# Attention score matmuls moved from zero-padded full-height contractions to two 64-row halves of the PE array, with the query operand, its loads, the causal-mask constant and the row-maximum chunk order reworked to match

A Trainium2 kernel in raw Bass, reviewed for correctness before it was run.

## The reference

~~~python
import numpy as np
import jax
import jax.numpy as jnp
def _softmax(x, axis=-1):
    return jax.nn.softmax(x, axis=axis)
def _gelu(x):
    return jax.nn.gelu(x, approximate=True)
def _silu(x):
    return jax.nn.silu(x)
def _sigmoid(x):
    return jax.nn.sigmoid(x)
def _layernorm(x, axis=-1, eps=1e-05):
    m = jnp.mean(x, axis=axis, keepdims=True)
    v = jnp.var(x, axis=axis, keepdims=True)
    return (x - m) / jnp.sqrt(v + eps)
def _scatter_add(tgt, idx, src, axis=0):
    return tgt.at[idx].add(src)
def _segment_sum(src, seg, n):
    return jax.ops.segment_sum(src, seg, n)
kernel_name = 'mk_prb_d1_jaxref_r8_92d24f'
def setup_inputs(seed: int=0):
    np.random.seed(seed)
    _w = jnp.asarray
    def _L0_attn_setup():
        import math
        import jax, jax.numpy as jnp
        import numpy as np
        L, D, H, F = (4, 128, 16, 512)
        HD = D // H
        EPS = 1e-05
        def get_alibi_slopes(num_heads):
            closest = 2 ** math.floor(math.log2(num_heads))
            base = 2 ** (-2 ** (-(math.log2(closest) - 3)))
            slopes = base ** np.arange(1, closest + 1)
            if closest != num_heads:
                extra_base = 2 ** (-2 ** (-(math.log2(2 * closest) - 3)))
                extra = extra_base ** np.arange(1, 2 * (num_heads - closest) + 1, 2)
                slopes = np.concatenate([slopes, extra])
            return jnp.asarray(slopes, dtype=jnp.float32)
        def build_mask(num_heads, T):
            pos = jnp.arange(T)
            dist = pos[None, :] - pos[:, None]
            alibi = get_alibi_slopes(num_heads)[:, None, None] * dist[None]
            causal = jnp.where(dist > 0, -jnp.inf, 0.0).astype(jnp.float32)
            return causal[None] + alibi
        def layer_norm(x, w, b):
            mu = jnp.mean(x, axis=-1, keepdims=True)
            var = jnp.mean(jnp.square(x - mu), axis=-1, keepdims=True)
            return (x - mu) * jax.lax.rsqrt(var + EPS) * w + b
        def mha(x, mask, Wi, bi, Wo, bo):
            B, T, _ = x.shape
            qkv = x @ Wi.T + bi
            q, k, v = jnp.split(qkv, 3, axis=-1)
            q = q.reshape(B, T, H, HD).transpose(0, 2, 1, 3)
            k = k.reshape(B, T, H, HD).transpose(0, 2, 1, 3)
            v = v.reshape(B, T, H, HD).transpose(0, 2, 1, 3)
            scores = jnp.einsum('bhqd,bhkd->bhqk', q, k) / math.sqrt(HD)
            scores = scores + mask[None]
            attn = jax.nn.softmax(scores, axis=-1)
            out = jnp.einsum('bhqk,bhkd->bhqd', attn, v)
            out = out.transpose(0, 2, 1, 3).reshape(B, T, D)
            return out @ Wo.T + bo
        key = jax.random.key(seed)
        ks = jax.random.split(key, 13)
        s = 0.02
        inp = {'x': jax.random.normal(ks[0], (2, 256, D), dtype=jnp.float32), 'in_proj_w': jax.random.normal(ks[1], (L, 3 * D, D), dtype=jnp.float32) * s, 'in_proj_b': jnp.zeros((L, 3 * D), dtype=jnp.float32), 'out_proj_w': jax.random.normal(ks[2], (L, D, D), dtype=jnp.float32) * s, 'out_proj_b': jnp.zeros((L, D), dtype=jnp.float32), 'ffn1_w': jax.random.normal(ks[3], (L, F, D), dtype=jnp.float32) * s, 'ffn1_b': jnp.zeros((L, F), dtype=jnp.float32), 'ffn2_w': jax.random.normal(ks[4], (L, D, F), dtype=jnp.float32) * s, 'ffn2_b': jnp.zeros((L, D), dtype=jnp.float32), 'ln1_w': jnp.ones((L, D), dtype=jnp.float32), 'ln1_b': jnp.zeros((L, D), dtype=jnp.float32), 'ln2_w': jnp.ones((L, D), dtype=jnp.float32), 'ln2_b': jnp.zeros((L, D), dtype=jnp.float32), 'final_w': jnp.ones((D,), dtype=jnp.float32), 'final_b': jnp.zeros((D,), dtype=jnp.float32)}
        return inp
    _L0_attn_in = _L0_attn_setup()
    def _L0_ffn_setup():
        import jax, jax.numpy as jnp
        import numpy as np
        D_MODEL = 128
        D_FF = 512
        NUM_EXPERTS = 8
        TOP_K = 2
        B, S = (4, 512)
        key = jax.random.key(seed)
        ks = jax.random.split(key, 7)
        s_dm = 1.0 / np.sqrt(D_MODEL)
        s_ff = 1.0 / np.sqrt(D_FF)
        return {'x': jax.random.normal(ks[0], (B, S, D_MODEL), jnp.float32), 'router_w': jax.random.normal(ks[1], (D_MODEL, NUM_EXPERTS), jnp.float32) * s_dm, 'router_b': jnp.zeros((NUM_EXPERTS,), jnp.float32), 'w1': jax.random.normal(ks[2], (NUM_EXPERTS, D_MODEL, D_FF), jnp.float32) * s_dm, 'b1': jnp.zeros((NUM_EXPERTS, D_FF), jnp.float32), 'w2': jax.random.normal(ks[3], (NUM_EXPERTS, D_FF, D_MODEL), jnp.float32) * s_ff, 'b2': jnp.zeros((NUM_EXPERTS, D_MODEL), jnp.float32)}
    _L0_ffn_in = _L0_ffn_setup()
    _d = {'L0_attn_x': _L0_attn_in['x'], 'L0_attn_in_proj_w': _L0_attn_in['in_proj_w'], 'L0_attn_in_proj_b': _L0_attn_in['in_proj_b'], 'L0_attn_out_proj_w': _L0_attn_in['out_proj_w'], 'L0_attn_out_proj_b': _L0_attn_in['out_proj_b'], 'L0_attn_ffn1_w': _L0_attn_in['ffn1_w'], 'L0_attn_ffn1_b': _L0_attn_in['ffn1_b'], 'L0_attn_ffn2_w': _L0_attn_in['ffn2_w'], 'L0_attn_ffn2_b': _L0_attn_in['ffn2_b'], 'L0_attn_ln1_w': _L0_attn_in['ln1_w'], 'L0_attn_ln1_b': _L0_attn_in['ln1_b'], 'L0_attn_ln2_w': _L0_attn_in['ln2_w'], 'L0_attn_ln2_b': _L0_attn_in['ln2_b'], 'L0_attn_final_w': _L0_attn_in['final_w'], 'L0_attn_final_b': _L0_attn_in['final_b'], 'L0_ffn_router_w': _L0_ffn_in['router_w'], 'L0_ffn_router_b': _L0_ffn_in['router_b'], 'L0_ffn_w1': _L0_ffn_in['w1'], 'L0_ffn_b1': _L0_ffn_in['b1'], 'L0_ffn_w2': _L0_ffn_in['w2'], 'L0_ffn_b2': _L0_ffn_in['b2']}
    _x0 = _d['L0_attn_x']
    _d['L0_attn_x'] = jax.random.normal(jax.random.fold_in(jax.random.key(seed), 1), (2, 1024, 128), dtype=_x0.dtype)
    del _x0
    return _d
def reference(L0_attn_x, L0_attn_in_proj_w, L0_attn_in_proj_b, L0_attn_out_proj_w, L0_attn_out_proj_b, L0_attn_ffn1_w, L0_attn_ffn1_b, L0_attn_ffn2_w, L0_attn_ffn2_b, L0_attn_ln1_w, L0_attn_ln1_b, L0_attn_ln2_w, L0_attn_ln2_b, L0_attn_final_w, L0_attn_final_b, L0_ffn_router_w, L0_ffn_router_b, L0_ffn_w1, L0_ffn_b1, L0_ffn_w2, L0_ffn_b2):
    def _L0_attn_ref(x, in_proj_w, in_proj_b, out_proj_w, out_proj_b, ffn1_w, ffn1_b, ffn2_w, ffn2_b, ln1_w, ln1_b, ln2_w, ln2_b, final_w, final_b):
        import math
        import jax, jax.numpy as jnp
        import numpy as np
        L, D, H, F = (4, 128, 16, 512)
        HD = D // H
        EPS = 1e-05
        def get_alibi_slopes(num_heads):
            closest = 2 ** math.floor(math.log2(num_heads))
            base = 2 ** (-2 ** (-(math.log2(closest) - 3)))
            slopes = base ** np.arange(1, closest + 1)
            if closest != num_heads:
                extra_base = 2 ** (-2 ** (-(math.log2(2 * closest) - 3)))
                extra = extra_base ** np.arange(1, 2 * (num_heads - closest) + 1, 2)
                slopes = np.concatenate([slopes, extra])
            return jnp.asarray(slopes, dtype=jnp.float32)
        def build_mask(num_heads, T):
            pos = jnp.arange(T)
            dist = pos[None, :] - pos[:, None]
            alibi = get_alibi_slopes(num_heads)[:, None, None] * dist[None]
            causal = jnp.where(dist > 0, -jnp.inf, 0.0).astype(jnp.float32)
            return causal[None] + alibi
        def layer_norm(x, w, b):
            mu = jnp.mean(x, axis=-1, keepdims=True)
            var = jnp.mean(jnp.square(x - mu), axis=-1, keepdims=True)
            return (x - mu) * jax.lax.rsqrt(var + EPS) * w + b
        def mha(x, mask, Wi, bi, Wo, bo):
            B, T, _ = x.shape
            qkv = x @ Wi.T + bi
            q, k, v = jnp.split(qkv, 3, axis=-1)
            q = q.reshape(B, T, H, HD).transpose(0, 2, 1, 3)
            k = k.reshape(B, T, H, HD).transpose(0, 2, 1, 3)
            v = v.reshape(B, T, H, HD).transpose(0, 2, 1, 3)
            scores = jnp.einsum('bhqd,bhkd->bhqk', q, k) / math.sqrt(HD)
            scores = scores + mask[None]
            attn = jax.nn.softmax(scores, axis=-1)
            out = jnp.einsum('bhqk,bhkd->bhqd', attn, v)
            out = out.transpose(0, 2, 1, 3).reshape(B, T, D)
            return out @ Wo.T + bo
        T = x.shape[1]
        mask = build_mask(H, T)
        for i in range(L):
            xn = layer_norm(x, ln1_w[i], ln1_b[i])
            x = x + mha(xn, mask, in_proj_w[i], in_proj_b[i], out_proj_w[i], out_proj_b[i])
            xn = layer_norm(x, ln2_w[i], ln2_b[i])
            h = jax.nn.gelu(xn @ ffn1_w[i].T + ffn1_b[i], approximate=False)
            x = x + (h @ ffn2_w[i].T + ffn2_b[i])
        return layer_norm(x, final_w, final_b)
    def _L0_ffn_ref(x, router_w, router_b, w1, b1, w2, b2):
        import jax, jax.numpy as jnp
        import numpy as np
        D_MODEL = 128
        D_FF = 512
        NUM_EXPERTS = 8
        TOP_K = 2
        B, S = (4, 512)
        Bx, Sx, D = x.shape
        xf = x.reshape(-1, D)
        logits = xf @ router_w + router_b
        top_w, sel = jax.lax.top_k(logits, TOP_K)
        gates = jax.nn.softmax(top_w, axis=-1)
        def body(i, acc):
            h = jax.nn.gelu(xf @ w1[i] + b1[i], approximate=False)
            out_i = h @ w2[i] + b2[i]
            gate_i = jnp.sum(gates * (sel == i), axis=-1, keepdims=True)
            return acc + out_i * gate_i
        out = jax.lax.fori_loop(0, NUM_EXPERTS, body, jnp.zeros_like(xf))
        return out.reshape(Bx, Sx, D)
    x = L0_attn_x
    xn = _layernorm(x, axis=-1)
    x = x + _L0_attn_ref(xn, L0_attn_in_proj_w, L0_attn_in_proj_b, L0_attn_out_proj_w, L0_attn_out_proj_b, L0_attn_ffn1_w, L0_attn_ffn1_b, L0_attn_ffn2_w, L0_attn_ffn2_b, L0_attn_ln1_w, L0_attn_ln1_b, L0_attn_ln2_w, L0_attn_ln2_b, L0_attn_final_w, L0_attn_final_b) + _L0_ffn_ref(xn, L0_ffn_router_w, L0_ffn_router_b, L0_ffn_w1, L0_ffn_b1, L0_ffn_w2, L0_ffn_b2)
    return x
_drawn_inputs = setup_inputs
def setup_inputs(seed=0):
    import zlib
    import numpy as np
    out = dict(_drawn_inputs(seed))
    spreads = {'L0_attn_in_proj_b': (0.0, 0.353),
     'L0_attn_out_proj_b': (0.0, 0.1),
     'L0_attn_ffn1_b': (0.0, 0.323),
     'L0_attn_ffn2_b': (0.0, 0.1),
     'L0_attn_ln1_w': (1.0, 0.6),
     'L0_attn_ln1_b': (0.0, 0.8),
     'L0_attn_ln2_w': (1.0, 0.6),
     'L0_attn_ln2_b': (0.0, 0.8),
     'L0_attn_final_w': (1.0, 0.2),
     'L0_attn_final_b': (0.0, 0.1),
     'L0_ffn_router_b': (0.0, 0.1),
     'L0_ffn_b1': (0.0, 0.329),
     'L0_ffn_b2': (0.0, 0.1)}
    factors = {'L0_attn_in_proj_w': 3.297}
    for name, (base, spread) in spreads.items():
        noise = np.random.default_rng([zlib.crc32(name.encode()), seed]).standard_normal(out[name].shape)
        drawn = base * np.exp(spread * noise) if base else spread * noise
        out[name] = jnp.asarray(drawn.astype(out[name].dtype))
    for name, factor in factors.items():
        out[name] = (out[name] * factor).astype(out[name].dtype)
    return out
~~~

## The kernel before

This version passed the check below.

Parts that the change does not touch are left out, as marked.

~~~python
from contextlib import ExitStack
import concourse.bass as bass
from concourse import mybir
F32 = mybir.dt.float32
BF16 = mybir.dt.bfloat16
U32 = mybir.dt.uint32
ALU = mybir.AluOpType
ACT = mybir.ActivationFunctionType
AXX = mybir.AxisListType.X
ds = bass.ds
B, T, D, L, H, F, E = 2, 1024, 128, 4, 16, 512, 8
P = 128
HD = D // H
NT = B * T // P
TB = T // P
G = 4
UN = B * H // G
FT = F // P
ROWS = 64
EPS = 1e-5
QSCALE = float(HD) ** -0.5
Q_PARTS = ((slice(0, 3),), (slice(3, 5),), (slice(5, 6),))
K_PARTS = ((slice(0, 1), slice(4, 6)), (slice(1, 4, 2),), (slice(2, 3),))
P1_CHUNKS = [(i, h, c, 512 * c, min(512, P * (i + 1) - 512 * c))
             for i in range(TB) for h in range(G) for c in range(1 + i // 4)]
P1N = len(P1_CHUNKS)
P1L = G * TB // 2
P2_JOBS = [(qh, kt, max(512 * qh, P * kt), 512 * (qh + 1) - max(512 * qh, P * kt))
           for qh, tiles in ((0, (0, 1, 2, 3)), (1, (4, 5, 6, 7, 0, 1, 2, 3))) for kt in tiles]
JOBN = len(P2_JOBS)
DIAG = [kt >= 4 * qh for qh, kt, _, _ in P2_JOBS]
SLOTS = 2 * JOBN
PH = UN // B
CHUNKS = (("E", 0), ("X", 0), ("X", 1), ("E", 1), ("E", 2), ("E", 3))
HBUF = (0, 1, 0, 1, 0, 1)
GELUS = ((0, 10), (0, 22), (1, 7), (2, 10), (2, 17), (3, 10))
H_AT = (((0, 4), (0, 6), (0, 8), (0, 10)), ((0, 18), (0, 19), (0, 20), (0, 21)), ((1, 4), (1, 5), (1, 6), (1, 7)),
        ((2, 4), (2, 6), (2, 8), (2, 10)), ((2, 11), (2, 12), (2, 14), (2, 16)), ((3, 4), (3, 6), (3, 8), (3, 10)))
Y_AT = (((0, 23), (0, 23), (1, 0), (1, 0)), ((1, 8), (1, 8), (1, 9), (1, 9)), ((1, 11), (1, 12), (1, 13), (1, 14)),
        ((2, 18), (2, 18), (2, 19), (2, 19)), ((3, 11), (3, 11), (3, 12), (3, 12)), ((3, 15), (3, 16), (3, 17), (3, 18)))
ON_SCALAR = [(k, f) for k in (0, 3, 5) for f in range(FT)] + [(4, 2), (4, 3)]
RECIP = (0, 5)
NORM = ((0, 9), (0, 10))
STATS2, STATS1 = ((0, 13), (0, 16)), ((1, 10), (1, 15))
FINAL = ((3, 1), (3, 3))
HI, MID = ((1, 19), (1, 23)), ((1, 22), (2, 5))
# ... lines 47 to 58 left out
FIRST_PLAN, PLAN, LAST_PLAN = plan(False, True), plan(True, True), plan(True, False, turns=3, chunks=5)
START = [((), k, c) for k, c in (("ln1", 0), ("ln1", 1), ("q", 0), ("k", 0), ("q", 1), ("k", 1), ("v", 0), ("v", 1),
                                 ("turn0", 0))]
START_BANK = (7, 5, 7, 5, 7, 5, 7, 5, 7)
START_AFTER = (0, 0, 2, 2, 3, 4, 5, 6, 8)
END = [((), k, c) for k, c in
       [("h", (5, f)) for f in range(FT)] + [("y", 5), ("wo", 0), ("wo", 1), ("ln2", 0), ("ln2", 1)]
       + [("h", (k, f)) for k in (1, 2) for f in range(FT)] + [("y", 1), ("y", 2)]]
END_BANK = (0, 1, 2, 3, 7, 6, 5, 4, 3) + tuple(range(8)) + (0, 1)
END_AFTER = (0,) * 4 + (4,) * 3 + (7, 7) + (9,) * 8 + (17, 17)
# ... lines 69 to 74 left out
def build(nc, x, cA, rA, cB, moe, router_w, rb_b2, fin, ident, identb, iota, mask, m2, kcon, qcon, out):
    with ExitStack() as ctx:
        def sb(name, shape, dt=F32):
            return ctx.enter_context(nc.sbuf_tensor(name, shape, dt))
        def sem(name):
            return ctx.enter_context(nc.semaphore(name))
        def dram(name, shape, dt=F32):
            return nc.dram_tensor(name, shape, dt, kind="Internal").ap()
        PS = ctx.enter_context(nc.psum_tensor("PS", [P, 8, 512], F32))
        kst = dram("kst", [B, H, ROWS, T], BF16)
        qst = dram("qst", [B, H, ROWS, T], BF16)
        onum = dram("onum", [UN, G * HD, T])
        oden = dram("oden", [UN * G, T])
        orec = dram("orec", [UN * G, T])
        idf = sb("idf", [P, P])
        idb = sb("idb", [P, P], BF16)
        io8 = sb("io8", [P, E])
        mkw = sb("mkw", [P, 512])
        mk2 = sb("mk2", [P, P], BF16)
        mhalf = sb("mhalf", [P, 4])
        rw = sb("rw", [P, E])
        rb = sb("rb", [P, E])
        b2e = sb("b2e", [E, D])
        finw = sb("finw", [P, 2, D])
        wA = sb("wA", [P, 3 * D + 4])
        wV = sb("wV", [P, D])
        wR = sb("wR", [P, 2, D])
        wB = sb("wB", [P, D + 2])
        NW = 2 * F + FT
        wE = [sb(f"wE{i}", [P, NW]) for i in range(3)]
        xin = sb("xin", [P, NT, D])
        xr = sb("xr", [P, NT, D])
        acc = sb("acc", [P, NT, D])
        xc = sb("xc", [P, NT, D])
# ... lines 109 to 117 left out
        i8f = sb("i8f", [P, NT, E])
        gd = sb("gd", [P, NT])
        ge = sb("ge", [P, NT])
        g1 = sb("g1", [P, NT])
        g2 = sb("g2", [P, NT])
        eq = sb("eq", [P, 2, NT, E])
        gate = sb("gate", [P, NT, E])
        gT = sb("gT", [E, NT * P])
        x32 = sb("x32", [P, B, 2, T])
        OT = x32[:, :, 0, :]
        rT = x32[:, :, 1, :]
        parts = sb("parts", [P, 3, 2, T], BF16)
        vsb = sb("vsb", [P, UN, TB, G * HD])
        vbuf = sb("vbuf", [P, 2, TB, G, 32])
        Kop = sb("Kop", [P, 4, 2, T], BF16)
        Qop = sb("Qop", [P, 2, 2, 2, T], BF16)
        mx = sb("mx", [P, 2, TB, G, 2])
        negm = sb("negm", [P, 2, TB, G])
        mres = sb("mres", [P, 2, TB, G])
        mp = sb("mp", [P, 2, TB, G, 3], BF16)
        mrow = sb("mrow", [G * 3, 2, T], BF16)
        PR = sb("PR", [P, 4, 2, 512])
        osb = sb("osb", [P, 2, 512])
        den = sb("den", [P, 2, P])
        hb = sb("hb", [P, 2, FT, 512])
        names = """c_const c_x c_wA c_wB c_con c_out
            s_lnst s_lnag s_lnve s_lnrs s_lnxc s_lnT s_lnev
            s_ms s_lgp s_lg s_v8 s_i8 s_gd s_ge s_g s_gate s_gTp s_gT s_a0p s_a0
            s_hi s_r s_mid s_lo s_bias s_full s_taken s_gelu
            s_p1 s_p1m s_negm s_mpool s_vb
            s_s2 s_exp s_pv s_oev s_rc s_onT s_fin""".split()
        S = {n: sem(n) for n in names}
        c_wE = [sem(f"c_wE{i}") for i in range(2)]
        c_ldl = [sem(f"c_ldl{i}") for i in range(2)]
        c_ldr = [sem(f"c_ldr{i}") for i in range(2)]
        c_m = [[sem(f"c_m{i}{half}") for half in range(2)] for i in range(2)]
        c_o = [sem(f"c_o{i}") for i in range(2)]
# ... lines 155 to 160 left out
        ODMA = 16 * 4
        STG = 16 * 7
        CR_EXP, CR_PV, CR_OEV = 2, 2, 1
# ... lines 164 to 168 left out
        kun = kst.rearrange("b (g a j) r t -> (b g) (j r) a t", a=2, j=2)
        qun = qst.rearrange("b (g a j) r t -> (b g) (j r) a t", a=2, j=2)
        kfill = kst.rearrange("b h (r k) t -> b (h r) k t", k=8)
        qfill = qst.rearrange("b h (r k) t -> b (h r) k t", k=8)
        MISC = PS[:, 7, :]
        TURN = MISC.bitcast(BF16)[0:3 * G, 0:512]
        x0 = xn0T[:, :, :].rearrange("p b t -> p (b t)")
        def wait_apart(eng, semaphore, value):
            eng.wait_ge(semaphore, value)
            eng.sem_inc(passed, 1)
        def half_tiles(row, c):
            return slice(TB * row + 4 * c, TB * row + 4 * c + 4)
        @block.sync
        def _(sp):
            for h in range(2):
                sp.dma_start(xin[:, TB * h:TB * h + TB, :], xv[:, TB * h:TB * h + TB, :]).then_inc(S["c_x"], 16)
            for dst, src in ((idf[:, :], ident), (idb[:, :], identb.bitcast(BF16)), (io8[:, :], iota), (mkw[:, :], mask),
                             (mk2[:, :], m2.bitcast(BF16)),
                             (rw[:, :], router_w),
                             (rb[:, :], rb_b2[0:1, 0:E].to_broadcast([P, E])),
                             (b2e[:, :], rb_b2[1:1 + E, :]),
                             (finw[:, :, :], fin.unsqueeze(0).to_broadcast([P, 2, D]))):
                sp.dma_start(dst, src).then_inc(S["c_const"], 16)
            def weights_A(q):
                sp.dma_start(wA[:, :], cA[ds(q, 1), :, :].rearrange("l p n -> (l p) n")).then_inc(S["c_wA"], 16)
                sp.dma_start(wV[:, :], rA[ds(q, 1), 0, :].to_broadcast([P, D])).then_inc(S["c_wA"], 16)
                sp.dma_start(wR[:, 0, :], rA[ds(q, 1), 1, :].to_broadcast([P, D])).then_inc(S["c_wA"], 16)
            def weights_B(f):
                sp.dma_start(wB[:, :], cB[ds(f, 1), :, NW:].rearrange("l p n -> (l p) n")).then_inc(S["c_wB"], 16)
                sp.dma_start(wE[2][:, :], cB[ds(f, 1), :, 0:NW].rearrange("l p n -> (l p) n")).then_inc(S["c_wB"], 16)
                sp.dma_start(wR[:, 1, :], rA[ds(f, 1), 2, :].to_broadcast([P, D])).then_inc(S["c_wB"], 16)
            def expert(e, par):
                sp.dma_start(wE[par][:, :], moe[ds(e, 1), :, :].rearrange("l p n -> (l p) n")).then_inc(c_wE[par], 16)
            weights_A(0)
            expert(0, 0)
            for b in range(B):
                for dst, src in ((kfill, kcov), (qfill, qcov)):
                    sp.dma_start(dst[b, :, 6:8, :], src).then_inc(S["c_con"], 16)
            sp.wait_ge(S["c_con"], 64)
            sp.wait_ge(S["s_ms"], 4)
            def load(u, par, kb, half):
                c = (c_ldl, c_ldr)[half][par]
                cols = slice(512 * half, 512 * half + 512)
                for j in range(2):
                    r = slice(ROWS * j, ROWS * j + ROWS)
                    sp.dma_start(Qop[r, par, j, :, cols], qun[u, r, :, cols]).then_inc(c, 16)
                sp.dma_start(Kop[:, kb, :, cols], kun[u, :, :, cols]).then_inc(c, 16)
            def staging(m, row, c, parts_of):
                cols = slice(512 * c, 512 * c + 512)
                for part in parts_of:
                    wait_apart(sp, S[("s_hi", "s_mid", "s_lo")[part]], m + 1)
                    for s, dst in ((0, qfill), (1, kfill)):
                        for blocks in (Q_PARTS, K_PARTS)[s][part]:
                            n = len(range(8)[blocks])
                            sp.dma_start(dst[row, :, blocks, cols],
                                         parts[:, part, s, cols].unsqueeze(1).to_broadcast([P, n, 512]))\
                                .then_inc(c_stg[row][c], 16)
            def minus_max(n, par, half):
                wait_apart(sp, S["s_taken"], n + 1)
                cols = slice(512 * half, 512 * half + 512)
                for h in range(G):
                    r = ROWS * (h % 2) + 8 * 3 + 7
                    sp.dma_start(Qop[r:r + 17:8, par, h % 2, h // 2, cols], mrow[3 * h:3 * h + 3, par, cols])\
                        .then_inc(c_m[par][half], 16)
            def outputs(u, U, qh):
                wait_apart(sp, S["s_oev"], 2 * U + qh + 1 + CR_OEV)
                cols = slice(512 * qh, 512 * qh + 512)
                sp.dma_start(oden[G * u:G * u + G, cols], osb[HD:P:32, qh, :]).then_inc(c_od[qh], 16)
                for h in range(G):
                    sp.dma_start(onum[u, HD * h:HD * h + HD, cols], osb[32 * h:32 * h + HD, qh, :])\
                        .then_inc(c_o[qh], 16)
            def sums_in(p, f, row):
                for qh in range(2):
                    wait_apart(sp, c_od[qh], 64 * p + 16)
                sp.dma_start(den[:, row, :], oden[half_heads(row), :].rearrange("h (c n) -> (h c) n", n=P))\
                    .then_inc(c_den[row], 16)
                for qh in range(2):
                    wait_apart(sp, c_o[qh], ODMA * 4 * p + ODMA)
# ... lines 247 to 256 left out
            def half_heads(row):
                return slice(H * row, H * row + H)
            def phase(p, b, f, q, base, contents):
                row = 1 - b
                if f is not None:
                    sums_in(p, f, row)
                for j in range(PH):
                    U, u, par = PH * p + j, PH * b + j, j % 2
                    minus_max(base + number(contents, "turn%d" % j, 1), par, 1)
                    if j == 0 and f is not None:
                        reciprocals_out(p, row)
                        if b == 1:
# ... lines 269 to 271 left out
                        reciprocals_in(f, row)
                    if j == 2 and q is not None:
                        staging(2 * p + 2, row, 0, (0, 1, 2))
                        staging(2 * p + 3, row, 1, (0, 1, 2))
                    outputs(u, U, 0)
                    if j == 0 and q is not None:
                        wait_apart(sp, S["s_taken"], base)
                        expert(p + 1, row)
                        if b == 1:
                            weights_A(q)
                    if j < 3 or q is not None:
                        minus_max(base + number(contents, "turn%d" % j, 0), 1 - par, 0)
                    if j < 2 or q is not None:
                        for half in range(2):
                            wait_apart(sp, S["s_s2"], 24 * U + (8, 24)[half])
# ... lines 287 to 300 left out
                phase(2 * l + 2, 0, l, l + 1, before(2 * l + 2), PLAN)
            phase(7, 1, L - 1, None, before(7), LAST_PLAN)
            sums_in(8, L - 1, 1)
            reciprocals_out(8, 1)
            reciprocals_in(L - 1, 1)
            for row in range(B):
                for c in range(2):
                    sp.wait_ge(S["s_fin"], 4 * (2 * row + c) + 4)
                    sp.dma_start(ov[:, half_tiles(row, c), :], xc[:, half_tiles(row, c), :]).then_inc(S["c_out"], 16)
            sp.wait_ge(S["c_out"], 64)
        @block.gpsimd
        def _(pool):
            pool.memset(mhalf[:, :], -0.5).then_inc(S["s_ms"], 1)
            pool.memset(vbuf[:, :, :, :, :], 1.0).then_inc(S["s_ms"], 1)
            pool.memset(mx[:, :, :, :, :], -3.0e38).then_inc(S["s_ms"], 1)
            pool.memset(Qop[:, :, :, :, :], 0.0).then_inc(S["s_ms"], 1)
            pool.wait_ge(S["s_ms"], 4)
            def rstd_of(idx, c):
                pool.wait_ge(S["s_lnve"], idx + 1)
                pool.tensor_tensor(rstd[:, c, :], ve[:, c, :], mhalf[:, :], ALU.pow).then_inc(S["s_lnrs"], 1)
            def split_mid(m, row, c):
                cols = slice(512 * c, 512 * c + 512)
                pool.wait_ge(S["s_hi"], m + 1)
                pool.tensor_tensor(x32[:, row, :, cols], x32[:, row, :, cols], parts[:, 0, :, cols],
                                   ALU.subtract).then_inc(S["s_r"], 1)
            def split_lo(m, row, c):
                cols = slice(512 * c, 512 * c + 512)
                pool.wait_ge(S["s_mid"], m + 1)
                pool.tensor_tensor(parts[:, 2, :, cols], x32[:, row, :, cols], parts[:, 1, :, cols],
                                   ALU.subtract).then_inc(S["s_lo"], 1)
            def add_bias(which, idx, row, c):
                pool.wait_ge(S["s_lnxc"], idx + 1)
# ... lines 333 to 338 left out
            def max_parts(U, par, half):
                n = 2 * U + half
                tiles = slice(4 * half, 4 * half + 4)
                wait_apart(pool, S["s_negm"], n + 1)
                pool.tensor_copy(mp[:, par, tiles, :, 0], negm[:, par, tiles, :]).then_inc(S["s_mpool"], 1)
# ... lines 344 to 351 left out
            def phase(p, b, f, q, base, contents):
                row = 1 - b
                for j in range(PH):
                    U, par = PH * p + j, j % 2
                    max_parts(U, par, 1)
                    if j == 2 and q is not None:
                        split_lo(2 * p + 2, row, 0)
                        split_mid(2 * p + 3, row, 1)
                    if j < 3 or q is not None:
                        if j == 3:
                            wait_apart(pool, S["s_taken"], base + number(contents, "v", 1) + 1)
                        wait_apart(pool, S["s_pv"], 12 * U + CR_PV)
                        values((PH * b + j + 1) % UN, 1 - par)
                    if j == 2 and q is not None:
                        split_lo(2 * p + 3, row, 1)
                    if j < 3 or q is not None:
                        max_parts(U + 1, 1 - par, 0)
                    if j == 0 and f is not None:
                        for c in range(2):
                            rstd_of(4 * p + 4 + c, c)
# ... lines 372 to 374 left out
                    if j == 1:
                        for c in range(2):
                            rstd_of(4 * p + 6 + c, c)
                            if q is not None:
                                if c == 0:
                                    wait_apart(pool, S["c_wA"], 48 * (q + 1))
                                add_bias(0, 4 * p + 6 + c, row, c)
                        if q is not None:
                            split_mid(2 * p + 2, row, 0)
            for i in range(4):
# ... lines 385 to 410 left out
        def _(act):
# ... lines 412 to 419 left out
            def x0_out(k):
                act.wait_ge(S["s_lnT"], k + 1)
                act.activation(x0[:, 512 * k:512 * k + 512], PS[:, k, :], ACT.Copy).then_inc(S["s_lnev"], 1)
            def turn_out(n, U, par, half):
                act.wait_ge(S["s_full"], n + 1)
                act.activation(mrow[:, par, 512 * half:512 * half + 512], TURN, ACT.Copy).then_inc(S["s_taken"], 1)
            def h_out(n, k, f, b):
                act.wait_ge(S["s_full"], n + 1)
# ... lines 428 to 433 left out
            def split_hi(m, row, c, taken):
                cols = slice(512 * c, 512 * c + 512)
                act.wait_ge(S["s_taken"], taken)
                act.activation(parts[:, 0, :, cols], x32[:, row, :, cols], ACT.Copy).then_inc(S["s_hi"], 1)
            def split_mid(m, row, c):
                cols = slice(512 * c, 512 * c + 512)
                act.wait_ge(S["s_r"], m + 1)
                act.activation(parts[:, 1, :, cols], x32[:, row, :, cols], ACT.Copy).then_inc(S["s_mid"], 1)
            def exps(U, c):
                t, a = c // 2, c % 2
# ... lines 444 to 449 left out
            def sums_out(U, qh):
                act.wait_ge(S["s_pv"], 12 * U + (4, 12)[qh] + CR_PV)
                act.wait_ge(c_od[qh], 16 * U + 16)
                act.wait_ge(c_o[qh], ODMA * U + ODMA)
                act.activation(osb[:, qh, :], PS[:, 4, :], ACT.Copy).then_inc(S["s_oev"], 1)
            def phase(p, b, f, q, base, contents):
                row = 1 - b
# ... lines 457 to 497 left out
            act.wait_ge(S["s_gTp"], 1)
            act.activation(gT[:, :], PS[0:E, 0:4, :], ACT.Copy).then_inc(S["s_gT"], 1)
            turn_out(number(START, "turn0", 0), 0, 0, 0)
            phase(0, 0, None, 0, len(START), FIRST_PLAN)
# ... lines 502 to 514 left out
        def _(pe):
            pe.sem_inc(S["s_pv"], CR_PV)
            def taken(n):
                if not (isinstance(n, int) and n == 0):
                    pe.wait_ge(S["s_taken"], n)
            def turn(n, U, par, half):
                pe.wait_ge(S["s_mpool"], 4 * (2 * U + half) + 4)
                taken(n)
                for i in range(4):
                    last = pe.transpose(TURN[:, P * i:P * i + P],
                                        mp[:, par, 4 * half + i, :, :].rearrange("p g c -> p (g c)"), idb[:, :])
                last.then_inc(S["s_full"], 1)
            def norm_turn(n, idx, row, c, bank=7):
                pe.wait_ge(S["s_lnxc"], idx + 1)
                taken(n)
                for t in range(4):
                    last = pe.transpose(PS[:, bank, P * t:P * t + P], xc[:, TB * row + 4 * c + t, :], idf[:, :])
                last.then_inc(S["s_full"], 1)
            def h_piece(n, k, i, f, b, row, bank=7):
# ... lines 534 to 541 left out
                taken(n)
                pe.matmul(PS[:, bank, :], w[:, P * f:P * f + P], src, start=True, stop=True).then_inc(S["s_full"], 1)
            def y_piece(n, k, g, b, j, bank=7):
                w = wE[b if CHUNKS[k][0] == "E" else 2]
# ... lines 546 to 548 left out
                for f in range(FT):
                    last = pe.matmul(PS[:, bank, P * j:P * j + P], hb[:, HBUF[k], f, P * j:P * j + P],
                                     w[:, F + P * f:F + P * f + P], start=(f == 0), stop=(f == FT - 1))
                if j == 3:
                    last.then_inc(S["s_full"], 1)
            def attention_out(n, m, f, row, c, bank=7):
# ... lines 555 to 557 left out
                for t in range(4):
                    last = pe.matmul(PS[:, bank, P * t:P * t + P], OT[:, row, P * (4 * c + t):P * (4 * c + t) + P],
                                     wB[:, 0:D], start=True, stop=True)
                last.then_inc(S["s_full"], 1)
            def project(n, s, q, row, c, bank=7):
                if s == 0:
                    wait_apart(pe, S["c_wA"], 48 * (q + 1))
                taken(n)
                if s < 2:
                    last = pe.matmul(PS[:, bank, :], wA[:, D * s:D * s + D], xnT[:, row, 512 * c:512 * c + 512],
                                     start=True, stop=True)
                else:
                    for t in range(4):
                        last = pe.matmul(PS[:, bank, P * t:P * t + P], xnT[:, row, P * (4 * c + t):P * (4 * c + t) + P],
                                         wA[:, 2 * D:3 * D], start=True, stop=True)
                last.then_inc(S["s_full"], 1)
            def p1_chunk(U, par, kb, nth, k, first=False):
                i, h, c, k0, n = P1_CHUNKS[k]
                if k == 0:
                    pe.wait_ge(c_ldl[par], 48 * (nth + 1))
                if k == P1L:
                    pe.wait_ge(c_ldr[par], 48 * (nth + 1))
                if k >= 2 or not first:
                    pe.wait_ge(S["s_p1m"], P1N * U + k - 1)
                pe.matmul(PS[:, 5 + k % 2, 0:n], Qop[:, par, h % 2, h // 2, P * i:P * i + P],
                          Kop[:, kb, h // 2, k0:k0 + n], start=True, stop=True).then_inc(S["s_p1"], 1)
            def p2_pair(U, par, kb, nth, c):
                t, a = c // 2, c % 2
                qh, kt, q0, n = P2_JOBS[t]
                if c == 0 or c == 8:
                    pe.wait_ge(c_m[par][c // 8], 64 * (nth + 1))
                pe.wait_ge(S["s_exp"], 24 * U + c - 1 + CR_EXP)
                for j in range(2):
                    bank = PS[:, 2 * (c % 2) + j, :]
                    last = pe.matmul(bank[:, 0:n], Kop[:, kb, a, P * kt:P * kt + P], Qop[:, par, j, a, q0:q0 + n],
                                     start=True, stop=not DIAG[t])
                    if DIAG[t]:
                        last = pe.matmul(bank[:, 0:P], mk2[:, :], idb[:, :], start=False, stop=True)
                last.then_inc(S["s_s2"], 1)
            def p2_values(U, par, t):
                qh, kt, q0, n = P2_JOBS[t]
                if t == 0:
                    pe.wait_ge(S["s_vb"], U + 1)
                if t in (0, 4):
                    pe.wait_ge(S["s_oev"], 2 * U + qh + CR_OEV)
                pe.wait_ge(S["s_exp"], 24 * U + 2 * t + 2 + CR_EXP)
                for h in range(G):
                    last = pe.matmul(PS[32 * h:32 * h + 32, 4, q0 - 512 * qh:512], vbuf[:, par, kt, h, :],
                                     PR[:, 2 * (t % 2) + h // 2, h % 2, 0:n],
                                     start=t in (0, 4), stop=t in (3, 11))
                last.then_inc(S["s_pv"], 1)
            def phase(p, b, f, q, base, contents):
                row = 1 - b
                place = f if b == 1 else q
                g0 = 0 if f is None else gelus_before(p)
                done = [k for k in range(6) if CHUNKS[k][0] == "E" or f is not None]
                for j in range(PH):
                    U, par, nth = PH * p + j, j % 2, 2 * p + j // 2
                    more = j < 3 or q is not None
                    for s in range(SLOTS):
                        if more:
                            p1_chunk(U + 1, 1 - par, (j + 1) % 4, nth + par, 2 * s)
                        p2_pair(U, par, j, nth, s)
                        for n, (spots, kind, which) in enumerate(contents):
                            if (j, s) in spots:
# ... lines 623 to 641 left out
                        if more:
                            p1_chunk(U + 1, 1 - par, (j + 1) % 4, nth + par, 2 * s + 1)
                        if s == 0 and not (f is None and j == 0):
                            p2_values(U - 1, 1 - par, JOBN - 1)
                        if s % 2 == 1 and s >= 3:
# ... lines 647 to 653 left out
            for k in range(4):
                pe.wait_ge(S["s_lnxc"], (1, 2, 5, 6)[k])
                for t in range(4):
                    last = pe.transpose(PS[:, k, P * t:P * t + P], xr[:, 4 * k + t, :], idf[:, :])
                last.then_inc(S["s_lnT"], 1)
            pe.wait_ge(S["s_lnev"], 4)
            for t in range(NT):
                last = pe.matmul(PS[:, 4, E * t:E * t + E], x0[:, P * t:P * t + P], rw[:, :], start=True, stop=True)
            last.then_inc(S["s_lgp"], 1)
            pe.wait_ge(S["s_taken"], 8)
            for k in range(P1N):
                p1_chunk(0, 0, 0, 0, k, first=True)
                if k == 8:
                    pe.wait_ge(S["s_gate"], 1)
                    for t in range(NT):
                        last = pe.transpose(PS[0:E, t // 4, P * (t % 4):P * (t % 4) + P], gate[:, t, :], idf[:, :])
                    last.then_inc(S["s_gTp"], 1)
                if k == 20:
# ... lines 672 to 674 left out
                if k >= 24 and k % 6 == 0:
                    j = (k - 24) // 6
                    for t in range(4 * j, 4 * j + 4):
                        last = pe.matmul(PS[:, j, P * (t % 4):P * (t % 4) + P], gT[:, P * t:P * t + P], b2e[:, :],
                                         start=True, stop=True)
                    last.then_inc(S["s_a0p"], 1)
            pe.wait_ge(S["s_a0"], 4)
# ... lines 682 to 703 left out
        def _(dve):
# ... lines 705 to 796 left out
            def maximum(U, par, k):
                i, h, c, k0, n = P1_CHUNKS[k]
                chunk = PS[:, 5 + k % 2, 0:n]
                if k0 + n == P * (i + 1):
                    wait_apart(dve, S["s_p1"], P1N * U + k + 1)
                    dve.tensor_tensor_reduce(chunk, chunk, mkw[:, 512 - n:512], 1.0, -3.0e38, ALU.add, ALU.max,
                                             mx[:, par, i, h, c:c + 1]).then_inc(S["s_p1m"], 1)
                else:
                    dve.wait_ge(S["s_p1"], P1N * U + k + 1)
                    dve.tensor_reduce(mx[:, par, i, h, c:c + 1], chunk, AXX, ALU.max).then_inc(S["s_p1m"], 1)
                if k == P1L - 1 or k == P1N - 1:
# ... lines 808 to 811 left out
            def ln_step(idx, row, c, first, now, ready):
                (j, k), (j0, s0) = now, first
                if (j, k) == (j0, 2 * s0 + 1):
                    if ready is not None:
                        wait_apart(dve, S["s_taken"], ready)
                    ln_sums(idx, row, c, xr)
# ... lines 818 to 825 left out
            def phase(p, b, f, q, base, contents):
                row = 1 - b
                for j in range(PH):
                    U, par = PH * p + j, j % 2
                    for k in range(P1N):
                        if j < 3 or q is not None:
                            maximum(U + 1, 1 - par, k)
                        now = (j, k // 2)
                        if k % 2 == 0:
                            for n, (spots, kind, which) in enumerate(contents):
                                if spots[-1] == now and not (kind == "h" and which in ON_SCALAR):
                                    out_of_bank(base + n, kind, which, p, 4 * p, b, row)
                        for c in range(2):
                            if f is not None:
                                ln_step(4 * p + 4 + c, row, c, STATS2[c], (j, k), base + number(contents, "wo", c) + 1)
                            ln_step(4 * p + 6 + c, row, c, STATS1[c], (j, k),
                                    None if f is None else base + number(contents, "y", 1 + c) + 1)
                        if k % 2 == 0:
                            continue
                        if f is not None and now == RECIP:
                            reciprocals(f, row)
                        for c in range(2):
                            if f is not None and now == NORM[c]:
                                normalise(f, row, c)
                            if q is None and now == FINAL[c]:
# ... lines 851 to 868 left out
            dve.wait_ge(S["s_lgp"], 1)
            dve.tensor_tensor(lg[:, :, :], PS[:, 4, 0:NT * E].rearrange("p (t e) -> p t e", e=E),
                              rb[:, :].unsqueeze(1).to_broadcast([P, NT, E]), ALU.add).then_inc(S["s_lg"], 1)
            dve.wait_ge(S["s_lg"], 1)
# ... lines 873 to 883 left out
            dve.tensor_scalar(gd[:, :], ge[:, :], 1.0, None, ALU.add).then_inc(S["s_g"], 1)
            dve.wait_ge(S["s_g"], 2)
            dve.reciprocal(g1[:, :], gd[:, :]).then_inc(S["s_g"], 1)
            for k in range(2):
                dve.tensor_tensor(eq[:, k, :, :], io8[:, :].unsqueeze(1).to_broadcast([P, NT, E]),
                                  i8f[:, :, k:k + 1].to_broadcast([P, NT, E]), ALU.is_equal).then_inc(S["s_g"], 1)
            dve.wait_ge(S["s_g"], 5)
            dve.tensor_tensor(g2[:, :], ge[:, :], g1[:, :], ALU.mult).then_inc(S["s_g"], 1)
            dve.tensor_tensor(eq[:, 0, :, :], eq[:, 0, :, :], g1[:, :].unsqueeze(2).to_broadcast([P, NT, E]), ALU.mult)\
                .then_inc(S["s_g"], 1)
            dve.wait_ge(S["s_g"], 7)
            dve.tensor_tensor(eq[:, 1, :, :], eq[:, 1, :, :], g2[:, :].unsqueeze(2).to_broadcast([P, NT, E]), ALU.mult)\
                .then_inc(S["s_g"], 1)
            dve.wait_ge(S["s_g"], 8)
            dve.tensor_tensor(gate[:, :, :], eq[:, 0, :, :], eq[:, 1, :, :], ALU.add).then_inc(S["s_gate"], 1)
            dve.wait_ge(S["s_ms"], 4)
            for k in range(P1N):
                maximum(0, 0, k)
                if k >= 26 and k % 6 == 2:
                    j = (k - 26) // 6
                    dve.wait_ge(S["s_a0p"], j + 1)
                    dve.tensor_copy(acc[:, 4 * j:4 * j + 4, :], PS[:, j, :].rearrange("p (t d) -> p t d", d=D))\
                        .then_inc(S["s_a0"], 1)
            phase(0, 0, None, 0, len(START), FIRST_PLAN)
            with dve.Fori(0, L - 1, 1) as l:
                phase(2 * l + 1, 1, l, l + 1, before(2 * l + 1), PLAN)
                phase(2 * l + 2, 0, l, l + 1, before(2 * l + 2), PLAN)
            phase(7, 1, L - 1, None, before(7), LAST_PLAN)
            base = before(7) + len(LAST_PLAN)
            for n, (_, kind, which) in enumerate(END):
                if (kind, which) == ("wo", 0):
# ... lines 915 to 931 left out
def bf16_bits(a):
    import numpy as np
    w = np.ascontiguousarray(a, np.float32).view(np.uint32).astype(np.uint64)
    return ((w + 0x7FFF + ((w >> 16) & 1)) >> 16).astype(np.uint16)
def bf16_parts(a, n=3):
    import numpy as np
    out = []
    r = np.asarray(a, np.float64)
    for _ in range(n):
        bits = bf16_bits(r)
        out.append(bits)
        r = r - (bits.astype(np.uint32) << 16).view(np.float32).astype(np.float64)
    return out
def constants():
    import numpy as np
    one = bf16_bits(1.0)
    pos = np.arange(P)
    mask = np.zeros((P, 512), np.float32)
    mask[:, 512 - P:] = np.where(pos[None, :] > pos[:, None], -1.0e30, 0.0)
    m2 = np.where(pos[None, :] > pos[:, None], -1.0e30, 0.0)
    kcon = np.zeros((H, 8, 2, T), np.uint16)
    qcon = np.zeros((H, 8, 2, T), np.uint16)
    slopes = (2.0 ** (-0.5 * np.arange(1, H + 1))).astype(np.float32)
    for h in range(H):
        pos = slopes[h].astype(np.float64) * np.arange(T)
        for i, part in enumerate(bf16_parts(pos)):
            kcon[h, i, 0] = part
        for i, part in enumerate(bf16_parts(-pos)):
            qcon[h, i, 1] = part
        qcon[h, 0:3, 0] = one
        kcon[h, 0:3, 1] = one
        kcon[h, 3:6, 1] = one
    return dict(ident=np.eye(P, dtype=np.float32), identb=bf16_bits(np.eye(P)),
                iota=np.tile(np.arange(E, dtype=np.float32), (P, 1)),
                mask=mask, m2=bf16_bits(m2),
                kcon=kcon.reshape(H * 8, 2, T), qcon=qcon.reshape(H * 8, 2, T))
def kernel(**inputs):
# ... lines 969 to 993 left out
    layout.update(constants())
    nc = _bacc.Bacc("TRN2", target_bir_lowering=False, num_devices=1)
    arrays, args = {}, {}
    for name, v in layout.items():
        v = _np.ascontiguousarray(v)
        arrays[f"in_{name}"] = v
        args[name] = nc.dram_tensor(f"in_{name}", v.shape, _mybir.dt.from_np(v.dtype), kind="ExternalInput").ap()
    args["out"] = nc.dram_tensor("out_0", (B, T, D), _mybir.dt.float32, kind="ExternalOutput").ap()
# ... lines 1002 to 1005 left out
~~~

## The change

Each pair of heads already sits stacked in the 128 partitions, 64 rows per head, but every score matmul contracted all 128 rows against a query copy zeroed in the other head's half. The change contracts only the head's own 64 rows, so that the two heads of a pair can run side by side in different row tiles of the PE array. `Qop` loses its zero-padded duplicate, its memset and one DMA per load. The diagonal mask is split into two 64-query sides, and `P1_CHUNKS` is reordered so that consecutive chunks alternate between row tiles and banks.

~~~diff
--- before.py
+++ after.py
@@ -21,9 +21,9 @@
 QSCALE = float(HD) ** -0.5
 Q_PARTS = ((slice(0, 3),), (slice(3, 5),), (slice(5, 6),))
 K_PARTS = ((slice(0, 1), slice(4, 6)), (slice(1, 4, 2),), (slice(2, 3),))
 P1_CHUNKS = [(i, h, c, 512 * c, min(512, P * (i + 1) - 512 * c))
-             for i in range(TB) for h in range(G) for c in range(1 + i // 4)]
+             for i in range(TB) for c in range(1 + i // 4) for h in range(G)]
 P1N = len(P1_CHUNKS)
 P1L = G * TB // 2
 P2_JOBS = [(qh, kt, max(512 * qh, P * kt), 512 * (qh + 1) - max(512 * qh, P * kt))
            for qh, tiles in ((0, (0, 1, 2, 3)), (1, (4, 5, 6, 7, 0, 1, 2, 3))) for kt in tiles]
@@ -89,9 +89,9 @@
         idf = sb("idf", [P, P])
         idb = sb("idb", [P, P], BF16)
         io8 = sb("io8", [P, E])
         mkw = sb("mkw", [P, 512])
-        mk2 = sb("mk2", [P, P], BF16)
+        mk2 = sb("mk2", [P, 2, P], BF16)
         mhalf = sb("mhalf", [P, 4])
         rw = sb("rw", [P, E])
         rb = sb("rb", [P, E])
         b2e = sb("b2e", [E, D])
@@ -129,9 +129,9 @@
         parts = sb("parts", [P, 3, 2, T], BF16)
         vsb = sb("vsb", [P, UN, TB, G * HD])
         vbuf = sb("vbuf", [P, 2, TB, G, 32])
         Kop = sb("Kop", [P, 4, 2, T], BF16)
-        Qop = sb("Qop", [P, 2, 2, 2, T], BF16)
+        Qop = sb("Qop", [P, 2, 2, T], BF16)
         mx = sb("mx", [P, 2, TB, G, 2])
         negm = sb("negm", [P, 2, TB, G])
         mres = sb("mres", [P, 2, TB, G])
         mp = sb("mp", [P, 2, TB, G, 3], BF16)
@@ -182,9 +182,9 @@
         def _(sp):
             for h in range(2):
                 sp.dma_start(xin[:, TB * h:TB * h + TB, :], xv[:, TB * h:TB * h + TB, :]).then_inc(S["c_x"], 16)
             for dst, src in ((idf[:, :], ident), (idb[:, :], identb.bitcast(BF16)), (io8[:, :], iota), (mkw[:, :], mask),
-                             (mk2[:, :], m2.bitcast(BF16)),
+                             (mk2[:, :, :], m2.bitcast(BF16)),
                              (rw[:, :], router_w),
                              (rb[:, :], rb_b2[0:1, 0:E].to_broadcast([P, E])),
                              (b2e[:, :], rb_b2[1:1 + E, :]),
                              (finw[:, :, :], fin.unsqueeze(0).to_broadcast([P, 2, D]))):
@@ -204,15 +204,12 @@
             for b in range(B):
                 for dst, src in ((kfill, kcov), (qfill, qcov)):
                     sp.dma_start(dst[b, :, 6:8, :], src).then_inc(S["c_con"], 16)
             sp.wait_ge(S["c_con"], 64)
-            sp.wait_ge(S["s_ms"], 4)
             def load(u, par, kb, half):
                 c = (c_ldl, c_ldr)[half][par]
                 cols = slice(512 * half, 512 * half + 512)
-                for j in range(2):
-                    r = slice(ROWS * j, ROWS * j + ROWS)
-                    sp.dma_start(Qop[r, par, j, :, cols], qun[u, r, :, cols]).then_inc(c, 16)
+                sp.dma_start(Qop[:, par, :, cols], qun[u, :, :, cols]).then_inc(c, 16)
                 sp.dma_start(Kop[:, kb, :, cols], kun[u, :, :, cols]).then_inc(c, 16)
             def staging(m, row, c, parts_of):
                 cols = slice(512 * c, 512 * c + 512)
                 for part in parts_of:
@@ -227,9 +224,9 @@
                 wait_apart(sp, S["s_taken"], n + 1)
                 cols = slice(512 * half, 512 * half + 512)
                 for h in range(G):
                     r = ROWS * (h % 2) + 8 * 3 + 7
-                    sp.dma_start(Qop[r:r + 17:8, par, h % 2, h // 2, cols], mrow[3 * h:3 * h + 3, par, cols])\
+                    sp.dma_start(Qop[r:r + 17:8, par, h // 2, cols], mrow[3 * h:3 * h + 3, par, cols])\
                         .then_inc(c_m[par][half], 16)
             def outputs(u, U, qh):
                 wait_apart(sp, S["s_oev"], 2 * U + qh + 1 + CR_OEV)
                 cols = slice(512 * qh, 512 * qh + 512)
@@ -312,10 +309,9 @@
         def _(pool):
             pool.memset(mhalf[:, :], -0.5).then_inc(S["s_ms"], 1)
             pool.memset(vbuf[:, :, :, :, :], 1.0).then_inc(S["s_ms"], 1)
             pool.memset(mx[:, :, :, :, :], -3.0e38).then_inc(S["s_ms"], 1)
-            pool.memset(Qop[:, :, :, :, :], 0.0).then_inc(S["s_ms"], 1)
-            pool.wait_ge(S["s_ms"], 4)
+            pool.wait_ge(S["s_ms"], 3)
             def rstd_of(idx, c):
                 pool.wait_ge(S["s_lnve"], idx + 1)
                 pool.tensor_tensor(rstd[:, c, :], ve[:, c, :], mhalf[:, :], ALU.pow).then_inc(S["s_lnrs"], 1)
             def split_mid(m, row, c):
@@ -573,27 +569,32 @@
                 last.then_inc(S["s_full"], 1)
             def p1_chunk(U, par, kb, nth, k, first=False):
                 i, h, c, k0, n = P1_CHUNKS[k]
                 if k == 0:
-                    pe.wait_ge(c_ldl[par], 48 * (nth + 1))
+                    pe.wait_ge(c_ldl[par], 32 * (nth + 1))
                 if k == P1L:
-                    pe.wait_ge(c_ldr[par], 48 * (nth + 1))
+                    pe.wait_ge(c_ldr[par], 32 * (nth + 1))
                 if k >= 2 or not first:
                     pe.wait_ge(S["s_p1m"], P1N * U + k - 1)
-                pe.matmul(PS[:, 5 + k % 2, 0:n], Qop[:, par, h % 2, h // 2, P * i:P * i + P],
-                          Kop[:, kb, h // 2, k0:k0 + n], start=True, stop=True).then_inc(S["s_p1"], 1)
+                r = slice(ROWS * (h % 2), ROWS * (h % 2) + ROWS)
+                pe.matmul(PS[:, 5 + k % 2, 0:n], Qop[r, par, h // 2, P * i:P * i + P],
+                          Kop[r, kb, h // 2, k0:k0 + n], start=True, stop=True).then_inc(S["s_p1"], 1)
             def p2_pair(U, par, kb, nth, c):
                 t, a = c // 2, c % 2
                 qh, kt, q0, n = P2_JOBS[t]
                 if c == 0 or c == 8:
                     pe.wait_ge(c_m[par][c // 8], 64 * (nth + 1))
                 pe.wait_ge(S["s_exp"], 24 * U + c - 1 + CR_EXP)
                 for j in range(2):
-                    bank = PS[:, 2 * (c % 2) + j, :]
-                    last = pe.matmul(bank[:, 0:n], Kop[:, kb, a, P * kt:P * kt + P], Qop[:, par, j, a, q0:q0 + n],
-                                     start=True, stop=not DIAG[t])
-                    if DIAG[t]:
-                        last = pe.matmul(bank[:, 0:P], mk2[:, :], idb[:, :], start=False, stop=True)
+                    r = slice(ROWS * j, ROWS * j + ROWS)
+                    last = pe.matmul(PS[:, 2 * (c % 2) + j, 0:n], Kop[r, kb, a, P * kt:P * kt + P],
+                                     Qop[r, par, a, q0:q0 + n], start=True, stop=not DIAG[t])
+                if DIAG[t]:
+                    for side in range(2):
+                        for j in range(2):
+                            r = slice(ROWS * j, ROWS * j + ROWS)
+                            last = pe.matmul(PS[:, 2 * (c % 2) + j, ROWS * side:ROWS * side + ROWS], mk2[r, side, :],
+                                             idb[r, r], start=False, stop=side == 1)
                 last.then_inc(S["s_s2"], 1)
             def p2_values(U, par, t):
                 qh, kt, q0, n = P2_JOBS[t]
                 if t == 0:
@@ -895,9 +896,9 @@
             dve.tensor_tensor(eq[:, 1, :, :], eq[:, 1, :, :], g2[:, :].unsqueeze(2).to_broadcast([P, NT, E]), ALU.mult)\
                 .then_inc(S["s_g"], 1)
             dve.wait_ge(S["s_g"], 8)
             dve.tensor_tensor(gate[:, :, :], eq[:, 0, :, :], eq[:, 1, :, :], ALU.add).then_inc(S["s_gate"], 1)
-            dve.wait_ge(S["s_ms"], 4)
+            dve.wait_ge(S["s_ms"], 3)
             for k in range(P1N):
                 maximum(0, 0, k)
                 if k >= 26 and k % 6 == 2:
                     j = (k - 26) // 6
@@ -947,9 +948,9 @@
     one = bf16_bits(1.0)
     pos = np.arange(P)
     mask = np.zeros((P, 512), np.float32)
     mask[:, 512 - P:] = np.where(pos[None, :] > pos[:, None], -1.0e30, 0.0)
-    m2 = np.where(pos[None, :] > pos[:, None], -1.0e30, 0.0)
+    m2 = np.where(pos[None, None, :] > (pos % ROWS)[:, None, None] + ROWS * np.arange(2)[None, :, None], -1.0e30, 0.0)
     kcon = np.zeros((H, 8, 2, T), np.uint16)
     qcon = np.zeros((H, 8, 2, T), np.uint16)
     slopes = (2.0 ** (-0.5 * np.arange(1, H + 1))).astype(np.float32)
     for h in range(H):
~~~

## The check

The check is the build for the chip, then a run in the instruction-level simulator with its race detector on. The run must end, and the outputs must be finite and agree with the reference within bounds. The ways it can end:

A. it passes
B. a data race: two accesses to the same memory (SBUF, PSUM or DRAM) that nothing orders, a PSUM bank conflict among them
C. a semaphore race: a wait that different increments can meet, or an increment or clear that is not ordered with a wait and can change what the wait sees
D. deadlock or hang: instructions wait on each other for ever, whether the build finds the cycle, the simulator stops, or the run times out
E. NaN or inf turns up in an output or on the way
F. wrong values: finite, but they differ from the reference by more than the check allows
G. a read of memory that was never written or still holds another tile's data, or an access out of bounds
H. the build refuses the kernel: no space, an operand or instruction that the hardware rules do not allow, or a check of the builder such as low-precision accumulation
I. the chip stops the program with an error

## The review, before the run

**Row tiles against PSUM banks (most at stake).** The Trainium skill's PSUM page says different row tiles must not write one bank at the same time, so each bank should belong to one tile.
- First pass: `for c ... for h in range(G)` emits four heads per (i, c). So k = 4m + h, and k % 2 = h % 2. Bank `5 + k % 2` is therefore fixed to rows `ROWS * (h % 2)`.
- P1N = 4·4·1 + 4·4·2 = 48 is even, so the parity survives unit boundaries. The old order (h outside c) would have broken this for i ≥ 4.
- Second pass: bank `2 * (c % 2) + j` takes only rows of half j, for scores and for both mask sides.
- Banks 4 and 7 still receive only matmuls from the untouched code. Banks 0–3 and 5 change hands at start-up behind `s_a0` ≥ 4 and `s_taken` ≥ 8.

**Chunk order and its consumers.** P1L = 16 is still the first chunk with i = 4, so the left/right load waits and the half-way maximum trigger hold. `maximum` indexes `mx` by (i, h, c) from the same list. Bank reuse waits for `P1N * U + k - 1`, which is chunk k−2 and position-based, so it is unaffected.

**Load counts.** `load` now issues two DMAs, so 32 per load against `32 * (nth + 1)`. For odd j the caller passes `nth + par`, which is (U+1)//2. Both visible waits were changed, and none of the code shown keeps a 48 for these semaphores.

**Memset counts.** Three memsets remain, and Pool and DVE wait for 3. SP's wait protected only the `Qop` memset against the loads. `mx` is ordered by the DVE wait, and `vbuf` by Pool's own wait and `s_vb`. An unseen wait for 4 would hang, but no other consumer of those memsets is apparent.

**Qop contents and reuse.** `qun[u, :, :, cols]` is [128, 2, 512], like `Qop[:, par, :, cols]`. With head = 2a + j, partition half h % 2 and slot h // 2 agree in the load, in `minus_max` and in both matmuls.
- The load covers every row. Blocks 0–5 come from staging and 6–7 from `qcov`, so nothing unwritten is read.
- Rows 31, 39 and 47 of each half return to zero at each load and get the negated maximum later. That write follows `s_taken` of the turn, which follows all first-pass reads of those columns.
- Half 0 is overwritten after `24 * U + 8`, when the eight pairs with q0 < 512 are done. Half 1 is overwritten after 24. Both counts rest on the pair's last matmul, and PE matmuls finish in program order.

**Mask.** `out[m, 64*side + n'] += mk2[64j + n', side, m]`, because `idb[r, r]` is a 64×64 identity in either half. The entry is −1e30 when m > n' + 64·side, which is key > query. Both sides together cover columns 0–127, as before. They accumulate with start=False onto columns already written by the score matmul (n ≥ 128 on the diagonal) in the same bank. Other banks' start flags cannot clear those bits. The last matmul issued (j = 1, side = 1) carries the `s_s2` increment.

**Operand rules.** Both SBUF operands start at the same partition, 0 or 64, with 64 rows. Outputs start at partition 0 and fit one bank. The TensorE page allows row positions in 32-row steps taken from the operands' start. `p2_values` already relies on the column position being derived without an argument. SBUF falls by 8 KiB per partition for `Qop` and grows by 256 bytes for `mk2`.

**m2.** The broadcast gives (128, 2, 128), `bf16_bits` keeps the shape, and the DMA shapes match. `pos` is still `arange(P)` on that line.

**Numerics.** Only products with zero were removed.

**Least trust.** The two row tiles running side by side in `p2_pair`, where one increment covers up to six matmuls in two tiles. Program-order completion and the bank-per-tile parity close it.

Chances: A 0.87, B 0.04, C 0.01, D 0.02, E 0.01, F 0.02, G 0.01, H 0.02, I 0.00

Forecast: A

## The result

The version passed the check. It also gave the right result on a Trainium2 chip.

## Which parts matter

Each of these was run through the same check:

- the change without its part at lines 208 to 214 (from `sp.wait_ge(S["s_ms"], 4)`) of the kernel before: was refused by the build ("IndexError: too many indices for AP: access pattern is 4-dimensional, but 5 were indexed /   line 1006, in kernel: build(nc, **args) /   line 181, in build: @block.sync")
- the change without its part at lines 231 to 317 (from `sp.dma_start(Qop[r:r + 17:8, par, h % 2, h // 2, cols], mrow[3 * h:3 *`) of the kernel before: was refused by the build ("IndexError: too many indices for AP: access pattern is 4-dimensional, but 5 were indexed /   line 1004, in kernel: build(nc, **args) /   line 181, in build: @block.sync")
- the change without its part at lines 577 to 595 (from `pe.wait_ge(c_ldl[par], 48 * (nth + 1))`) of the kernel before: was refused by the build ("IndexError: too many indices for AP: access pattern is 4-dimensional, but 5 were indexed /   line 998, in kernel: build(nc, **args) /   line 510, in build: @block.tensor")

## Why

**The new shape of `Qop`.** The three runs with a part left out were all refused with "too many indices for AP: access pattern is 4-dimensional, but 5 were indexed". They show that the declaration must change together with the loads, with the part holding `minus_max` and the memset, and with the matmuls. All three stopped at the build, so they say nothing about counts, masks or banks. The rest of this account is read from the code.

**Why the memset could go.** The old load filled only half the partitions of each `j` copy, and a 128-row contraction also read the other half. Now `Qop[:, par, :, cols]` is loaded on all partitions, and each matmul reads `Qop[r, ...]` and `Kop[r, ...]` for one head. The products dropped were products with zero. The same `r` on both operands keeps one head's queries with that head's keys, on the same rows.

**Counts.** Each `load` now issues two DMAs on its semaphore, 32 in all, against `32 * (nth + 1)`. For odd `j` the caller passes `nth + par`, which is (U+1)//2, the index of that unit among those of its parity.
- Had 48 stayed, the first `p1_chunk` on PE would wait at 48 while one load gives 32. A further load of that parity follows SP's wait for `24 * U + (8, 24)[half]`. PE reaches those increments only after this chunk, so both would stop (not run).
- `s_ms` now ends at 3, and Pool and DVE wait for 3. A wait for 4 left behind would never be met (not run).

**First-pass banks.** Chunk k goes to bank `5 + k % 2`. `pe.wait_ge(S["s_p1m"], P1N * U + k - 1)` makes it wait until DVE has finished chunk k−2, the chunk before it in that bank; the first two chunks of unit 0 skip this wait, as no chunk precedes them there. This alone keeps two first-pass matmuls from meeting in one bank, in either chunk order. The new order makes k % 2 = h % 2 hold for i ≥ 4 as well, so all neighbouring chunks take different row halves. P1N is 48 and P1L still falls on the first chunk with i = 4.

**Second-pass banks.** Here no wait separates the two heads. The bank expression `2 * (c % 2) + j` does it, since within `p2_pair` half `j` is the only writer of its bank, in the scores and in both mask sides. Bank reuse two pairs later waits on `s_exp`. Sending both halves to one bank would put two row tiles there unordered (not run).

**Mask.** `mk2[r, side, :]` times `idb[r, r]` adds, at key m and query 64·side + n', the value for m > n' + 64·side. The start partition cancels through `pos % ROWS`. On the diagonal n is at least 128, so all masked columns were just written by the score matmul of the same bank, and `start=False` accumulates. On a chip, two slips would give wrong values (not run): `idb[r, 0:64]` is a zero block for j = 1, which drops that head's mask, and `start=True` would overwrite scores.

**Completion.** One `s_s2` increment sits on the last of up to six matmuls. It covers them all because matmuls complete in program order across row tiles.

**Not settled.** No run reverts the chunk order, the mask split or a count alone. Any gain in speed is not shown. Some consumers, such as the body of `exps`, lie in lines left out, and the passing check stands in for them.

## On a chip

A simulator pass leaves open how two row tiles overlap in real time: the Trainium skill's PSUM page says that different row tiles writing one bank × quadrant at the same time raise an error, or give silently wrong sums when the output is one or two columns wide. By the code each second-pass bank has one row half as its writer, and each first-pass bank is drained before it is written again. The chip run reported above also gave the right result, though one result does not show every timing.

## The review in hindsight

The forecast was right. The deciding step was to follow each bank to its writing row half: "bank `2 * (c % 2) + j` takes only rows of half j, for scores and for both mask sides". With the load count of 32 and the mask formula worked out index by index, that closed the main ways to fail.

One premise is stricter than the code needs. In the paragraph on row tiles sharing a bank, the review asks that "each bank should belong to one tile" and says "The old order (h outside c) would have broken this for i ≥ 4". That is true of the parity, but it reads as if the reorder were needed for safety. The old order would indeed have sent both row halves to one bank. But `pe.wait_ge(S["s_p1m"], P1N * U + k - 1)` already keeps chunk k behind DVE's read of chunk k−2, so the two never meet there. The review cites this very wait one paragraph later without connecting it. By the code, the reorder puts every two neighbouring chunks in different row tiles, where the old order did so for only some pairs at i ≥ 4; the old order combined with the new matmuls was not run.

The place named for least trust, `p2_pair`, was well chosen: there the bank index alone, with no wait, separates the two heads.

## What to carry to other kernels

When full-height matmuls are split into row tiles, list for every PSUM bank which row tile writes it, and where two tiles of one tiling mode share a bank and quadrant, find the wait or explicit drain that separates them. When a load loses a DMA or a memset goes away, recount each wait on that semaphore and check that the remaining loads write every row the matmuls still read. When a mask or bias is added by a further matmul, check which identity block it uses and that its columns were just written under the same bank's start flag.
